# A change to a kernel

A Trainium2 kernel in raw Bass. Each change is traced through the code before it is run; then its result is given, and at the end why.

## The inputs

From the reference program:

~~~python
kernel_name = 'mk_vit_tower_d1_tok_img256_r4_ccaee5'
~~~

The reference program's inputs, by name, type and shape:

~~~text
x: float32 [4, 64, 56, 56]
L0_tok_w1: float32 [192, 64]
L0_tok_b1: float32 [192]
L0_tok_w2: float32 [64, 64]
L0_tok_b2: float32 [64]
L0_tok_pos_emb: float32 [7, 7]
L0_attn_Wq: float32 [64, 64]
L0_attn_Wk: float32 [64, 64]
L0_attn_Wv: float32 [64, 64]
L0_ffn_Wr: float32 [64, 8]
L0_ffn_br: float32 [8]
L0_ffn_W1: float32 [8, 64, 128]
L0_ffn_b1: float32 [8, 128]
L0_ffn_W2: float32 [8, 128, 64]
L0_ffn_b2: float32 [8, 64]
L0_ffn_gamma: float32 [64]
L0_ffn_beta: float32 [64]
~~~

## The kernel

This version passes the check below. Parts that the changes do not touch are left out, as marked.

~~~python
import math
import numpy as np
import concourse.bass as bass
from concourse import mybir
from contextlib import ExitStack
F32 = mybir.dt.float32
F16 = mybir.dt.float16
BF16 = mybir.dt.bfloat16
I32 = mybir.dt.int32
LOW = F16
ALU = mybir.AluOpType
ACT = mybir.ActivationFunctionType
AX = mybir.AxisListType
B, C, HT = 4, 64, 56
WS, NH = 4, 8
WT = WS * WS
# ... lines 17 to 19 left out
TILES = -(-NTOK // 128)
UT = 5
UPB = TILES // UT
UNITS = B * UPB
UP = UT * 4
UC = UP * WT
UTOK = UT * 128
HF = UTOK // 2
NE, NF = 8, 128
EPS = 1e-5
RW = HT + 2
RAWW = 6 + HT * RW + 2
KC = 512
NKC = 3
UPRIGHT = 12
# ... lines 35 to 41 stand in the diff
def constants():
    p = np.arange(128)
    c = np.zeros((128, C_END), np.float32)
    c[:, C_ID:C_ID + 128] = np.eye(128)
# ... lines 46 to 51 stand in the diff
    for t in range(TILES):
        for q in range(128):
            pair = 4 * t + q // 32
            if pair >= NPAIR:
                continue
            wi, wj = pair // (NW // 2), 2 * (pair % (NW // 2)) + q % 32 // 16
            qi, qj = q % WT // WS, q % WS
            for k in range(WT):
                ki, kj = k // WS, k % WS
                if (wi == NW - 1 and (qi >= half) != (ki >= half)) or (wj == NW - 1 and (qj >= half) != (kj >= half)):
                    edge[q, t, k] = -1e30
    c[:, C_EDGE:C_EDGE + TILES * WT] = edge.reshape(128, -1)
# ... lines 64 to 71 stand in the diff
        def sb(name, shape, dt=F32):
            return ctx.enter_context(nc.sbuf_tensor(name, shape, dt))
        def sem(name):
            return ctx.enter_context(nc.semaphore(name))
        two = ctx.enter_context(nc.psum_tensor("banks34", [128, 1024], F32))
        bank = [two[:, 512 * (i - 3):512 * (i - 3) + 512] if i in (3, 4) else ctx.enter_context(nc.psum_tensor(f"bank{i}", [128, 512], F32)) for i in range(8)]
        xw = sb("xw", [128, UNITS * UC])
        x3 = xw[:, :].rearrange("p (t c) -> p t c", c=C)
        h = sb("h", [128, B * TILES, C])
        xv = sb("xv", [128, B * TILES, C])
        xt = sb("xt", [128, B * TILES * 128], F16)
        cs = sb("cs", [128, C_END])
        id16 = sb("id16", [128, 128], F16)
        bias = sb("bias", [128, TILES, WT])
        wt = sb("wt", [128, W_END])
        posq = wt[:, W_POS:W_POS + WT]
        valid = sb("valid", [128, UT])
# ... lines 89 to 95 stand in the diff
        scr = sb("scr", [128, 22300])
        at = [0]
        def cut(n, dt=F32):
            words = n if dt in (F32, I32) else -(-n // 2)
            a = scr[:, at[0]:at[0] + words]
            at[0] += words
            assert at[0] <= 22300, at[0]
            return a if dt == F32 else a.bitcast(dt)
        raw = [cut(RAWW) for _ in range(2)]
        qb = [cut(UP * 32).rearrange("p (n q) -> p n q", q=32) for _ in range(2)]
# ... lines 106 to 114 stand in the diff
        ots = cut(384)
        xnu = cut(UTOK, F16).rearrange("p (t c) -> p t c", c=128)
        ln_s = sb("ln_s", [128, 8 * UT])
        ln_c = sb("ln_c", [128, UT * C])
        ln_q = sb("ln_q", [128, UT * C])
# ... lines 120 to 123 left out
        p32 = [cut(UTOK) for _ in range(NP)]
        qh = [cut(UTOK, F16) for _ in range(3)]
        ql = [cut(UTOK, F16) for _ in range(3)]
# ... lines 127 to 129 left out
        mxk = [cut(UT * (2 * NKC + 1)).rearrange("p (t k) -> p t k", k=2 * NKC + 1) for _ in range(2)]
        mq = cut(UT)
        zm = cut(UT * C, F16).rearrange("p (t c) -> p t c", c=C)
        xt3 = [cut(384) for _ in range(2)]
        hs = [[cut(UTOK) for _ in range(2)] for _ in range(2)]
        y1 = cut(UT * C)
        yo = [cut(UT * C).rearrange("p (t c) -> p t c", c=C) for _ in range(2)]
        y2 = [cut(UT * C) for _ in range(2)]
        w2f = ln_q[:, 0:C]
# ... lines 139 to 141 left out
        pick = [cut(128) for _ in range(NE)]
# ... lines 143 to 149 left out
        ln_c3 = [ln_c[:, :], cut(UT * C)]
# ... lines 151 to 155 left out
        an = sb("an", [128, 128])
# ... lines 157 to 162 left out
        ones = sb("ones", [128, 128])
        S = {n: sem(n) for n in (
# ... lines 165 to 168 left out
            "band_ordered",
# ... lines 170 to 172 left out
            "setup_done",
            "buffers_zeroed",
            "queries_projected",
            "keys_projected",
            "values_projected",
# ... lines 178 to 191 stand in the diff
            "win_out_picked",
            "win_out_transposed",
            "win_out_t_copied",
            "projection_ready",
            "residual_ready",
            "variance_ready",
            "root_ready",
            "tokens_normed",
            "tokens_transposed",
            "tokens_t_copied",
# ... lines 202 to 240 left out
        class Chain:
            def __init__(self, eng, name):
                self.eng, self.sem, self.n = eng, S[name], 0
            def __call__(self, ins, lag=0, meanwhile=None):
                self.n += 1
                ins.then_inc(self.sem, 1)
                if meanwhile:
# ... lines 248 to 253 stand in the diff
            return ap.to_broadcast(shape)
        def tk(ap, c=C):
            return ap.rearrange("p (t c) -> p t c", c=c)
        def unit_tiles(u):
            return slice(u * UT, u * UT + UT)
        PAIRS = UT * NKC
        def global_order():
# ... lines 261 to 264 left out
            for g, n in enumerate(per_group):
# ... lines 266 to 268 left out
            def pairs(n):
                got = []
                for _ in range(min(n, len(queue))):
# ... lines 272 to 276 left out
            work = [("Q", 0, 0), ("Q", 0, 1)] + [("M", 0, n) for n in range(PAIRS)] + [("L", 0, 0)]
            work += [("Q", 1, 0), ("Q", 1, 1), ("T", 0, 0), ("T", 0, 1)]
            for g in range(UNITS * GROUPS):
# ... lines 280 to 287 left out
                if r == 0 and j >= 1:
                    work += [("F", j - 1, 0)]
                work += [("V", j, GROUP * r + k) for k in range(GROUP)]
                work += pairs(per_group[g] - 1)
            return work + [("F", UNITS - 1, 0)]
# ... lines 293 to 296 left out
        def bank_order():
            free = {k: 0 for k in (0, 1, 2, 3, 5, 6, 7)}
            pe, reader, choice = 0, {"exp": 0, "max": 0}, {}
            for kind, i, n in global_work:
                if kind == "V":
                    pe += 526
                for part in range(WRITES[kind]):
# ... lines 304 to 310 left out
                    choice[kind, i, n, part] = k
            return choice
        bank_of = bank_order()
        job_of, njobs = {}, 0
        for kind, i, n in global_work:
# ... lines 316 to 322 stand in the diff
        def bands_needed(u):
            b, s_ = u // UPB, u % UPB
            return NW * b + min(NW, -(-UP * (s_ + 1) // (NW // 2)))
        def band_rows(u):
            s_ = u % UPB
            return list(range(8 * UT * s_ // NW, min(NW, 8 * UT * (s_ + 1) // NW)))
# ... lines 329 to 331 left out
        def out_bank(kind, i, n, part=0):
            return bank[bank_of[kind, i, n, part]]
# ... lines 334 to 341 left out
        def _(sp):
# ... lines 343 to 353 left out
            sp.dma_start(wt[:, :], wts).then_inc(S["win_weights_loaded"], 16)
# ... lines 355 to 363 left out
            for b in range(2, B):
                sp.wait_ge(S["band_ordered"], NW * (b - 1))
# ... lines 366 to 388 left out
        def _(g):
            ch = Chain(g, "gpsimd_chain")
            for b in range(B):
                ch(g.memset(xw[:, b * UPB * UC + NPAIR * WT:(b + 1) * UPB * UC], 0.0))
            ch(g.memset(ones[:, :], 1.0))
            ch(g.memset(nhalf[:, :], -0.5))
            ch(g.memset(valid[:, :], 1.0))
            ch(g.memset(valid[64:128, UT - 1:UT], 0.0))
            ch(g.memset(xv[:, :, 63:64], 1.0))
            ch(g.memset(xv.rearrange("p (b t) c -> p b t c", b=B)[64:128, :, TILES - 1, 63:64], 0.0))
            g.wait_ge(S["consts_loaded"], 16)
            g.tensor_copy(id16[:, :], ident).then_inc(S["setup_done"], 1)
            g.wait_ge(S["setup_done"], 1)
# ... lines 402 to 408 left out
            def order(b, wi):
                band = raw[b % 2][:, 6 + wi * WS * RW:6 + (wi + 1) * WS * RW].rearrange("p (i c) -> p i c", c=RW)
                src = band[:, :, 0:56].rearrange("p i (m q) -> p m i q", q=8)[:, :, :, 0:4]
                at0 = b * UPB * UC + wi * (NW // 2) * WT
                dst = xw[:, at0:at0 + (NW // 2) * WT].rearrange("p (m i q) -> p m i q", i=WS, q=WS)
                g.tensor_copy(dst, src).then_inc(S["band_ordered"], 1)
                g.wait_ge(S["band_ordered"], NW * b + wi + 1)
            def s_shift(u):
                g.wait_ge(S["scores_max_ready"], 2 * u + 2)
# ... lines 418 to 428 stand in the diff
                g.tensor_tensor(y, var, nhalf[:, :], ALU.pow).then_inc(S["root_ready"], 1)
            wrap(0, 0, HEAD_ROWS)
            for wi in range(NW):
                if wi == HEAD_ROWS // WS - 1:
                    wrap(0, HEAD_ROWS)
                order(0, wi)
                if wi == 5:
                    g.wait_ge(S["win_weights_loaded"], NW1)
                    g.tensor_tensor(bias[:, :, :], cs[:, C_EDGE:C_EDGE + TILES * WT].rearrange("p (t k) -> p t k", k=WT),
# ... lines 438 to 452 stand in the diff
                    if b < B:
                        if s_ == 0:
# ... lines 455 to 460 stand in the diff
                g.wait_ge(S["expert_input_ready"], i + 1)
                hu = h[:, unit_tiles(i), :]
                ch(g.tensor_tensor(hu, hu, bc(ber[:, :].rearrange("p (o c) -> p o c", o=1), [128, UT, C]), ALU.add))
            g.wait_ge(S["glob_weights_loaded"], NW2)
            for i in range(UNITS - 2):
                root(UNITS + i, ln_s[:, :])
                add_beta(i)
            root(2 * UNITS - 2, ln_s[:, :])
            add_beta(UNITS - 2)
            root(2 * UNITS - 1, ln_s[:, :])
            add_beta(UNITS - 1)
            def out_rest(u):
                g.wait_ge(S["out_normed"], u + 1)
                y3 = tk(y2[u % 2])
                ch(g.tensor_tensor(y3, y3, bc(gar[:, :].rearrange("p (o c) -> p o c", o=1), [128, UT, C]), ALU.mult))
                if u >= 2:
                    g.wait_ge(S[f"tokens_out{u % 2}"], 16 * (u // 2))
                g.tensor_tensor(yo[u % 2], y3, h[:, unit_tiles(u), :], ALU.add).then_inc(S["out_ready"], 1)
                g.wait_ge(S["out_ready"], u + 1)
            def add_second_bias(u):
                g.wait_ge(S["expert_input_transposed"], u + 1)
                g.wait_ge(S["second_weights_ready"], 2 * (u // UPB) + 2)
                x3u = x3[:, unit_tiles(u), :]
                g.tensor_tensor(x3u, x3u, bc(b2s[:, u // UPB, :].rearrange("p (o c) -> p o c", o=1), [128, UT, C]), ALU.add).then_inc(S["residual_biased"], 1)
            add_second_bias(0)
            add_second_bias(1)
            for u in range(UNITS):
                root(2 * UNITS + u, ln_s3[u % 2])
# ... lines 489 to 494 left out
        def _(a):
            ch = Chain(a, "scalar_chain")
            a.dma_start(cs[:, :], cst).then_inc(S["consts_loaded"], 16)
# ... lines 498 to 500 left out
            def out_t_copy(u):
                a.wait_ge(S["win_out_transposed"], u + 1)
                if u >= 1:
                    a.wait_ge(S["projection_ready"], u)
                a.activation(ots, bank[7][:, 0:384], ACT.Copy).then_inc(S["win_out_t_copied"], 1)
            def place_queries(u):
                a.wait_ge(S["queries_projected"], u + 1)
                if u >= 2:
                    a.wait_ge(S["win_scores_ready"], u - 1)
                for hf in range(2):
                    r = slice(64 * hf, 64 * hf + 64)
                    a.activation(qb[u % 2][r, :, 16 * hf:16 * hf + 16], halves(bank[0][r, 0:UC]), ACT.Identity,
                                 bias=bqs[r, :], scale=float(1 / math.sqrt(C / NH))).then_inc(S["queries_placed"], 1)
            def probs_t_copy(u):
                a.wait_ge(S["probs_transposed"], u + 1)
                if u >= 1:
                    a.wait_ge(S["win_out_ready"], u)
                a.activation(pts.rearrange("p n (w k) -> p n w k", k=WT)[:, :, 0::2, :],
                             two[:, 0:UTOK].rearrange("p (n w k) -> p n w k", w=2, k=WT), ACT.Copy).then_inc(S["probs_t_copied"], 1)
            def bias_keys(u):
# ... lines 521 to 523 left out
                a.activation(kk, bank[1][:, 0:UC], ACT.Identity, bias=bkc).then_inc(S["keys_biased"], 1)
            def win_exp(u):
                a.wait_ge(S["scores_shifted"], u + 1)
                if u >= 1:
                    a.wait_ge(S["probs_transposed"], u)
                a.activation(pn, s1, ACT.Exp).then_inc(S["win_exp_ready"], 1)
# ... lines 530 to 540 stand in the diff
                    a.wait_ge(S["win_out_ready"], u - 1)
                for q in range(4):
# ... lines 543 to 552 stand in the diff
            a.wait_ge(S["product_part_ready"], 3)
            a.wait_ge(S["window_phase_done"], 1)
            def q_high(i, hf):
                if i >= 3 and hf == 0:
                    a.wait_ge(S["energies_ready"], 2 * TILES * (i - 2))
                a.wait_ge(S["job_computed"], job_of["Q", i, hf, 0] + 1)
                a.activation(qh[i % 3][:, HF * hf:HF * hf + HF], out_bank("Q", i, hf)[:, 0:HF], ACT.Copy).then_inc(S["query_high"], 1)
            def unnorm(i):
# ... lines 561 to 563 left out
                for hf in range(2):
                    r = slice(64 * hf, 64 * hf + 64)
                    a.activation(un[r, HF * hf:HF * hf + HF], bank[4][r, 0:HF], ACT.Copy).then_inc(S["sums_copied"], 1)
            def exponentials(i, k):
# ... lines 568 to 572 left out
                for hf in range(2):
                    a.wait_ge(S["energies_ready"], 2 * g + hf + 1)
                    a.activation(p32[g % NP][:, HF * hf:HF * hf + HF], out_bank("E", i, k, hf)[:, 0:HF], ACT.Exp, scale=sc[:, 1:2]).then_inc(S["exp_ready"], 1)
            for kind, i, n in global_work:
                if kind == "Q":
                    q_high(i, n)
                elif kind == "E":
                    exponentials(i, n)
            unnorm(UNITS - 1)
            def pick_expert(n, e0, e1):
                for e in range(e0, e1):
# ... lines 584 to 586 left out
                    a.activation(pick[e], ident, ACT.Copy, scale=cf[:, m:m + 1]).then_inc(S["diagonal_ready"], 1)
# ... lines 588 to 593 left out
            for u in range(UNITS):
# ... lines 595 to 597 left out
                a.activation(xt3[u % 2], bank[0][:, 0:384], ACT.Copy).then_inc(S["expert_input_t_copied"], 1)
# ... lines 599 to 616 left out
                a.dma_start(dst, src).then_inc(S["out_stored"], 16)
        @block.tensor
        def _(t):
            t.wait_ge(S["win_weights_loaded"], NW1)
# ... lines 621 to 627 stand in the diff
            def queries(u):
                if u >= 3:
# ... lines 630 to 647 stand in the diff
                    t.wait_ge(S["values_placed"], 4 * u)
                for j in range(4):
                    for q in range(4):
                        at = C_REP + 32 * j
                        l = t.matmul(bank[3 + j // 2][32 * q:32 * q + 32, j % 2 * 160:j % 2 * 160 + 160].rearrange("p (n c) -> p n c", c=16),
                                     cs[:, at:at + 32], v2.rearrange("p (n c) -> p n c", c=C)[:, :, 16 * q:16 * q + 16], start=True, stop=True)
                l.then_inc(S["values_repeated"], 1)
            def scores(u):
# ... lines 656 to 669 stand in the diff
                l.then_inc(S["probs_transposed"], 1)
            def weighted_values(u):
                t.wait_ge(S["probs_t_copied"], u + 1)
                t.wait_ge(S["values_placed"], 4 * u + 4)
                t.wait_ge(S["queries_placed"], 2 * min(u + 3, UNITS))
                if u >= 1:
                    t.wait_ge(S["win_out_picked"], u)
                for p in range(UP):
# ... lines 678 to 690 stand in the diff
            def project(u):
                t.wait_ge(S["win_out_t_copied"], u + 1)
                for j in range(3):
                    l = t.matmul(bank[7][:, 128 * j:128 * j + 128], ots[:, 128 * j:128 * j + 128], w2b, start=True, stop=True)
# ... lines 695 to 701 stand in the diff
                    dst = bank[2][:, :].bitcast(F16)[:, i * 128:i * 128 + 128]
                    if u % UPB * UT + i < UPRIGHT:
                        l = t.transpose(dst, xnu[:, i, :], id16[:, :])
                    else:
                        t.transpose(dst[0:64], xnu[:, i, 64:128], id16[:, :])
# ... lines 707 to 714 stand in the diff
            t.wait_ge(S["glob_weights_centred"], 3)
            t.wait_ge(S["tokens_t_copied"], UNITS)
            t.matmul(bank[2][:, 0:128], wq2[:, :], wk2[:, :], start=True, stop=True).then_inc(S["glob_products_ready"], 1)
            t.transpose(bank[3][:, 0:64], wv2[:, :], cs[0:64, C_ID:C_ID + 64]).then_inc(S["glob_products_ready"], 1)
            t.wait_ge(S["product_part_ready"], 3)
            t.wait_ge(S["window_phase_done"], 1)
            t.wait_ge(S["tokens_t_copied"], UNITS)
            last_exp, last_use = {}, {}
            def freed(kind, i, n, part=0):
                k = bank_of[kind, i, n, part]
# ... lines 725 to 728 left out
                last_exp[k], last_use[k] = (2 * (i * TILES + n) + part + 1, 0) if kind == "E" else (0, job_of[kind, i, n, part] + 1)
# ... lines 730 to 736 left out
            def q_max(i, n):
                tt, kc = n // NKC, n % NKC
# ... lines 739 to 741 left out
                for side in range(2):
                    r = slice(64 * side, 64 * side + 64)
                    c0 = (i // UPB * TILES + UPRIGHT * side) * 128 + kc * KC
                    t.matmul(pair[side][:, 0:KC], qh[i % 3][r, tt * 128:tt * 128 + 128], xt[r, c0:c0 + KC], start=True, stop=True).then_inc(S["job_computed"], 1)
# ... lines 746 to 751 left out
            def max_rows(i, hf):
                t.wait_ge(S["maxima_ready"], i + 1)
                bk_ = freed("T", i, hf)
                for c0 in (0, 128, 256):
                    lo = hf * HF + c0
                    n = min(128, HF - c0)
                    while n > 0:
                        tt, p0 = lo // 128, lo % 128
# ... lines 760 to 820 left out
            t.matmul(bank[6][0:B, 32:32 + NE], ones[0:B, 0:B], rt[0:B, 0:NE], start=True, stop=True).then_inc(S["router_step_tensor"], 1)
            keep_warm(bank[2], 36)
            t.wait_ge(S["router_step_vector"], 3)
            t.matmul(bank[6][:, 64:64 + 4 * B * NE], ones[0:B, :], cf[0:B, :], start=True, stop=True).then_inc(S["router_step_tensor"], 1)
# ... lines 825 to 878 left out
        def _(v_):
            v = v_
            ch = Chain(v, "vector_chain")
            NORM = 6
            def norm_stage(n, j, src, dst, masked, signal=None, meanwhile=None):
                s, m, q, var, y = (ln_s[:, k * UT:(k + 1) * UT] for k in range(5))
                c3, q3 = tk(ln_c[:, :]), tk(ln_q[:, :])
                if j == 0:
                    ch(v.tensor_reduce(s, src, AX.X, ALU.add), 0, meanwhile)
                    ch(v.tensor_scalar(m, s, 1.0 / C, None, ALU.mult), 0, meanwhile)
                elif j == 1:
                    ch(v.tensor_tensor(c3, src, bc(m.rearrange("p (t o) -> p t o", o=1), [128, UT, C]), ALU.subtract), 0, meanwhile)
                elif j == 2:
                    ch(v.tensor_tensor(q3, c3, c3, ALU.mult), 0, meanwhile)
                elif j == 3:
                    ch(v.tensor_reduce(q, q3, AX.X, ALU.add), 0, meanwhile)
                elif j == 4:
                    v.tensor_scalar(var, q, 1.0 / C, EPS, ALU.mult, ALU.add).then_inc(S["variance_ready"], 1)
                else:
                    v.wait_ge(S["root_ready"], n + 1)
                    if masked:
                        ch(v.tensor_tensor(y, y, valid[:, :], ALU.mult))
                    n = dst.shape[-1]
                    l = v.tensor_tensor(dst, c3[:, :, 0:n], bc(y.rearrange("p (t o) -> p t o", o=1), [128, UT, n]), ALU.mult)
                    if signal is None:
                        ch(l)
                    else:
                        l.then_inc(signal, 1)
            def split(src, dst, n):
                ch(v.tensor_copy(dst[:, :, 0:n], src[:, :, 0:n]))
                return v.tensor_tensor(dst[:, :, C:C + n], src[:, :, 0:n], dst[:, :, 0:n], ALU.subtract)
            ch(v.memset(o, 0.0))
            ch(v.memset(pts, 0.0))
            ch(v.memset(v2, 0.0))
            ch(v.memset(xnu[:, :, :], 1.0))
# ... lines 914 to 926 stand in the diff
                for i, n in ((0, 4), (1, 1)):
                    dst = s1[:, 512 * i:512 * i + 128 * n].rearrange("p (t h k) -> p t h k", h=NH, k=WT)
                    src = bank[5 + i][:, 0:128 * n].rearrange("p (t h k) -> p t h k", h=NH, k=WT)
# ... lines 930 to 948 stand in the diff
                v.tensor_reduce(mx, s1.rearrange("p (n k) -> p n k", k=WT), AX.X, ALU.max).then_inc(S["scores_max_ready"], 1)
            def residual(u):
                v.wait_ge(S["projection_ready"], u + 1)
# ... lines 952 to 1002 stand in the diff
                    l = v.tensor_scalar(wgt[:, 64 * hf:64 * hf + 64], wgt[:, 64 * hf:64 * hf + 64], wgt[:, 63:64], None, ALU.subtract)
                    if hf:
                        ch(l)
# ... lines 1006 to 1008 left out
            ch(v.tensor_tensor(wvx[:, 64:66], cs[:, C_ID + 63:C_ID + 65], cs[:, C_ID + 127:C_ID + 129], ALU.add))
            ch(v.tensor_copy(an[:, :], bank[2][:, 0:128]))
            v.tensor_reduce(sc[:, 0:1], an[:, :], AX.X, ALU.max, apply_absolute_value=True).then_inc(S["product_max_ready"], 1)
            v.wait_ge(S["product_max_ready"], 2)
            ch(v.tensor_scalar(sc[:, 1:2], sc[:, 1:2], 1e-30, None, ALU.max))
            ch(v.reciprocal(sc[:, 2:3], sc[:, 1:2]))
            ch(v.tensor_scalar(an[:, :], an[:, :], sc[:, 2:3], None, ALU.mult))
            for j in range(3):
                v.tensor_copy(a3[:, j, :], an[:, :]).then_inc(S["product_part_ready"], 1)
                if j < 2:
                    v.wait_ge(S["product_part_ready"], j + 1)
                    ch(v.tensor_tensor(an[:, :], an[:, :], a3[:, j, :], ALU.subtract))
            v.wait_ge(S["tokens_t_copied"], UNITS)
            v.wait_ge(S["win_out_ready"], UNITS)
# ... lines 1023 to 1025 left out
            def q_low(i, hf):
                v.wait_ge(S["query_high"], 2 * i + hf + 1)
                c = slice(HF * hf, HF * hf + HF)
                v.tensor_tensor(ql[i % 3][:, c], out_bank("Q", i, hf)[:, 0:HF], qh[i % 3][:, c], ALU.subtract).then_inc(S["job_used"], 1)
            def k_max(i, n, side):
# ... lines 1031 to 1034 left out
                v.tensor_reduce(mxk[i % 2][:, n // NKC, k:k + 1], out_bank("M", i, n, side)[:, 0:KC], AX.X, ALU.max).then_inc(S["job_used"], 1)
# ... lines 1036 to 1039 left out
            def q_shift(i, n):
                v.wait_ge(S["job_computed"], job_of["T", i, n, 0] + 1)
                c = slice(HF * n, HF * n + HF)
                v.tensor_tensor(qh[i % 3][32:64, c], out_bank("T", i, n)[32:64, 0:HF], qh[i % 3][32:64, c], ALU.add).then_inc(S["job_used"], 1)
            def top(i):
# ... lines 1045 to 1048 left out
                v.tensor_scalar(zm[:, :, 63:64], mq.rearrange("p (t o) -> p t o", o=1), -1.0, None, ALU.mult).then_inc(S["maxima_ready"], 1)
            def close(i):
# ... lines 1051 to 1058 left out
                hu = h[:, unit_tiles(i), :]
# ... lines 1060 to 1089 left out
            v.tensor_scalar(acc3t[0:64, :], bank[4][0:64, 384:384 + B], 1.0 / NTOK, None, ALU.mult).then_inc(S["router_step_vector"], 1)
# ... lines 1091 to 1093 left out
            def softmax(src, dst, k):
                ch(v.tensor_reduce(R(2, 1), src, AX.X, ALU.max))
                v.tensor_scalar(R(3), src, R(2, 1), None, ALU.subtract).then_inc(S["logits_shifted"], 1)
# ... lines 1097 to 1115 left out
            v.tensor_scalar(R(17, 2), R(10)[:, 0:2], R(10)[:, 0:1], None, ALU.subtract).then_inc(S["logits_shifted"], 1)
# ... lines 1117 to 1137 left out
            for e in range(NE):
                v.tensor_scalar(pick1[e], ident, cf[:, NE + e:NE + e + 1], None, ALU.mult).then_inc(S["diagonal_ready_vector"], 1)
# ... lines 1140 to 1144 left out
            def choose(n):
# ... lines 1146 to 1154 left out
                v.tensor_scalar(w2s[:, n, :], w2p, gt, None, ALU.mult).then_inc(S["second_weights_ready"], 1)
            choose(0)
            choose(1)
            def norm_tail(u):
                y = ln_s3[u % 2][:, 4 * UT:5 * UT]
                v.wait_ge(S["root_ready"], 2 * UNITS + u + 1)
# ... lines 1161 to 1164 left out
            for u in range(UNITS):
# ... lines 1166 to 1175 left out
                c3, q3 = tk(ln_c3[u % 2]), tk(ln_q[:, :])
                ch(v.tensor_reduce(s, y3, AX.X, ALU.add))
                ch(v.tensor_scalar(m, s, 1.0 / C, None, ALU.mult))
                ch(v.tensor_tensor(c3, y3, bc(m.rearrange("p (t o) -> p t o", o=1), [128, UT, C]), ALU.subtract))
                ch(v.tensor_tensor(q3, c3, c3, ALU.mult))
                if u >= 1:
                    norm_tail(u - 1)
                ch(v.tensor_reduce(q, q3, AX.X, ALU.add))
                v.tensor_scalar(var, q, 1.0 / C, EPS, ALU.mult, ALU.add).then_inc(S["variance_ready"], 1)
            norm_tail(UNITS - 1)
_W = ["x", "wts", "Wq", "Wk", "Wv", "Wr", "br", "W1", "b1_t", "W2", "fb2", "gamma", "beta", "cst"]
def kernel(**i):
    import concourse.bacc as bacc
    from concourse.bass_utils import run_bass_kernel_spmd as run
    a = {k: np.asarray(v) for k, v in i.items()}
    w1 = a["L0_tok_w1"].reshape(C, 3, C)
    b1 = a["L0_tok_b1"].reshape(C, 3)
    he = np.arange(C).reshape(C // NH, NH).T.reshape(-1)
    wts = np.zeros((128, W_END), a["x"].dtype)
    for hf in range(2):
        r = slice(64 * hf, 64 * hf + 64)
        for c, m in ((W_Q, w1[:, 0]), (W_K, w1[:, 1]), (W_O, a["L0_tok_w2"])):
            wts[r, c + 64 * hf:c + 64 * hf + 64] = m.T
        wts[r, W_BQ], wts[r, W_BK] = b1[:, 0], b1[:, 1]
# ... lines 1200 to 1206 stand in the diff
    given = {
        "x": a["x"], "wts": wts, "Wq": a["L0_attn_Wq"], "Wk": a["L0_attn_Wk"], "Wv": a["L0_attn_Wv"],
        "Wr": a["L0_ffn_Wr"], "br": a["L0_ffn_br"].reshape(1, NE), "W1": a["L0_ffn_W1"], "b1_t": a["L0_ffn_b1"].T, "W2": a["L0_ffn_W2"],
        "fb2": a["L0_ffn_b2"], "gamma": a["L0_ffn_gamma"].reshape(1, C), "beta": a["L0_ffn_beta"].reshape(1, C), "cst": constants(),
# ... lines 1211 to 1213 left out
    for name in _W:
        arrays[f"in_{name}"] = np.ascontiguousarray(given[name])
# ... lines 1216 to 1221 left out
~~~

## The check

Each version is built for the chip and then run in the instruction-level simulator with its race detector on. The run must end, and the outputs must be finite and agree with the reference within bounds. A version can fail by a data race, a semaphore race, a deadlock, NaN or inf, wrong values, a read of memory that it has not written, or a refusal by the build. The simulator fills memory that was never written with NaN and refuses most reads of bytes that still belong to an earlier tile.

## Change 1, to the kernel above

~~~diff
--- before.py
+++ after.py
@@ -35,7 +35,7 @@
 REST = NTOK - 128 * UPRIGHT - KC * NKC
 CAPACITY = float(math.ceil(B * NTOK * 1.25 / NE))
 HEAD_ROWS = 20
-C_ID, C_REP, C_HEAD, C_EDGE = 0, 128, 256, 264
+C_ID, C_REP, C_HEAD, C_BLOCK, C_EDGE = 0, 128, 256, 264, 272
 C_RANK = C_EDGE + TILES * WT
 C_DIAG = C_RANK + NE
 C_END = C_DIAG + B
@@ -46,6 +46,7 @@
     m = np.arange(32)
     for j in range(4):
         c[:, C_REP + 32 * j:C_REP + 32 * j + 32] = (p[:, None] // 64 == m[None] // WT) & (p[:, None] % 64 // WT == j) & (p[:, None] % WT == m[None] % WT)
+    c[:, C_BLOCK:C_BLOCK + NH] = p[:, None] // WT == np.arange(NH)[None]
     c[:, C_HEAD:C_HEAD + NH] = p[:, None] % NH == np.arange(NH)[None]
     half = WS // 2
     edge = np.zeros((128, TILES, WT), np.float32)
@@ -64,8 +65,8 @@
     c[:, C_RANK:C_RANK + NE] = NE - np.arange(NE)[None]
     c[:, C_DIAG:C_DIAG + B] = p[:, None] == np.arange(B)[None]
     return c
-W_Q, W_K, W_V, W_O, W_BV, W_B2, W_POS, W_BQ, W_BK = 0, 128, 256, 384, 512, 576, 640, 656, 657
-W_END = 658
+W_Q, W_K, W_V, W_O, W_BV, W_B2, W_POS, W_BQ, W_BK = 0, 128, 256, 384, 512, 513, 577, 593, 594
+W_END = 595
 def vit_tower(nc, x, wts, Wq, Wk, Wv, Wr, br, W1, b1_t, W2, fb2, gamma, beta, cst, out, tok):
     ctx = ExitStack()
     with ctx:
@@ -89,7 +90,7 @@
         nhalf = sb("nhalf", [128, UT])
         wqb, wkb, wvb, w2b = (wt[:, c:c + 128] for c in (W_Q, W_K, W_V, W_O))
         bqc, bkc = wt[:, W_BQ:W_BQ + 1], wt[:, W_BK:W_BK + 1]
-        bvr, b2r = wt[:, W_BV:W_BV + C], wt[:, W_B2:W_B2 + C]
+        bvc, b2r = wt[0:C, W_BV:W_BV + 1], wt[:, W_B2:W_B2 + C]
         bqs = sb("bqs", [128, 1])
         acc3 = sb("acc3", [128, B - 1, C])
         ident = cs[:, C_ID:C_ID + 128]
@@ -106,9 +107,9 @@
         km = cut(UP * 128).rearrange("p (n h k) -> p n h k", h=NH, k=WT)
         v2 = cut(2 * UC)
         kk = cut(UC)
-        vb = [cut(2 * UP * C).rearrange("p (n c) -> p n c", c=C) for _ in range(2)]
+        vb = [cut(2 * UP * (C + NH)).rearrange("p (n c) -> p n c", c=C + NH) for _ in range(2)]
         s1 = cut(UTOK)
-        mx, den, rden = (cut(UT * NH) for _ in range(3))
+        mx, rden = (cut(UT * NH) for _ in range(2))
         pn = cut(UTOK)
         pts = cut(UP * 3 * WT).rearrange("p (n k) -> p n k", k=3 * WT)
         o = cut(6 * C)
@@ -178,14 +179,17 @@
             "queries_placed",
             "keys_biased",
             "key_head_masked",
-            "values_biased",
+            "values_copied",
             "values_repeated",
+            "value_bias_ready",
+            "value_bias_projected",
+            "tokens_scaled",
+            "tokens_high",
             "values_placed",
             "win_scores_ready",
             "scores_max_ready",
             "scores_shifted",
             "win_exp_ready",
-            "win_probs_ready",
             "probs_transposed",
             "probs_t_copied",
             "win_out_ready",
@@ -248,6 +252,12 @@
                     meanwhile()
                 if self.n > lag:
                     self.eng.wait_ge(self.sem, self.n - lag)
+            def mark(self, ins):
+                self.n += 1
+                ins.then_inc(self.sem, 1)
+                return self.n
+            def done(self, n):
+                self.eng.wait_ge(self.sem, n)
         def halves(ap):
             return ap.rearrange("p (n q) -> p n q", q=WT)
         def bc(ap, shape):
@@ -316,7 +326,7 @@
             for part in range(0 if kind == "E" else WRITES[kind]):
                 job_of[kind, i, n, part] = njobs
                 njobs += 1
-        STAGES = 6
+        STAGES = 8
         def unit_of(it, stage):
             u = it - stage
             return u if 0 <= u < UNITS else None
@@ -418,11 +428,21 @@
                 s = s1.rearrange("p (n k) -> p n k", k=WT)
                 g.tensor_tensor(s, s, bc(mx.rearrange("p (n o) -> p n o", o=1), [128, UT * NH, WT]), ALU.subtract).then_inc(S["scores_shifted"], 1)
                 g.wait_ge(S["scores_shifted"], u + 1)
-            def p_norm(u):
-                g.wait_ge(S["win_exp_ready"], 2 * u + 2)
-                g.tensor_tensor(pn.rearrange("p (n k) -> p n k", k=WT), pn.rearrange("p (n k) -> p n k", k=WT),
-                                bc(rden.rearrange("p (n o) -> p n o", o=1), [128, UT * NH, WT]), ALU.mult).then_inc(S["win_probs_ready"], 1)
-                g.wait_ge(S["win_probs_ready"], u + 1)
+            def scale_tokens(u):
+                y = ln_s[:, 4 * UT:5 * UT]
+                g.wait_ge(S["root_ready"], u + 1)
+                if u % UPB == UPB - 1:
+                    ch(g.tensor_tensor(y, y, valid[:, :], ALU.mult))
+                xvu = xv[:, unit_tiles(u), 0:63]
+                g.tensor_tensor(xvu, tk(ln_c[:, :])[:, :, 0:63], bc(y.rearrange("p (t o) -> p t o", o=1), [128, UT, 63]), ALU.mult).then_inc(S["tokens_scaled"], 1)
+                if u >= 1:
+                    g.wait_ge(S["tokens_transposed"], u)
+                if u % UPB == UPB - 1:
+                    ch(g.tensor_copy(xnu[:, :, 63:128:64], bc(valid[:, :].rearrange("p (t o) -> p t o", o=1), [128, UT, 2])))
+                elif u % UPB == 0 and u:
+                    ch(g.tensor_copy(xnu[:, :, 63:128:64], ones[:, 0:2 * UT].rearrange("p (t o) -> p t o", o=2)))
+                g.wait_ge(S["tokens_scaled"], u + 1)
+                g.tensor_copy(xnu[:, :, 0:63], xvu).then_inc(S["tokens_high"], 1)
             def root(n, stats):
                 var, y = (stats[:, k * UT:(k + 1) * UT] for k in (3, 4))
                 g.wait_ge(S["variance_ready"], n + 1)
@@ -438,15 +458,6 @@
                                     bc(posq.rearrange("p (o k) -> p o k", o=1), [128, TILES, WT]), ALU.add).then_inc(S["setup_done"], 1)
                     g.wait_ge(S["setup_done"], 2)
             for it in range(UNITS + STAGES):
-                u = unit_of(it, 5)
-                if u is not None:
-                    root(u, ln_s[:, :])
-                u = unit_of(it, 3)
-                if u is not None:
-                    p_norm(u)
-                u = unit_of(it, 2)
-                if u is not None:
-                    s_shift(u)
                 u = unit_of(it, 1)
                 if u is not None:
                     b, s_ = u // UPB + 1, u % UPB
@@ -455,6 +466,13 @@
                             wrap(b)
                         for wi in range(3 * s_, min(NW, 3 * s_ + 3)):
                             order(b, wi)
+                u = unit_of(it, 2)
+                if u is not None:
+                    s_shift(u)
+                u = unit_of(it, 5)
+                if u is not None:
+                    root(u, ln_s[:, :])
+                    scale_tokens(u)
             g.wait_ge(S["product_max_ready"], 1)
             g.partition_all_reduce(sc[:, 1:2], sc[:, 0:1], 128, bass.bass_isa.ReduceOp.max).then_inc(S["product_max_ready"], 1)
             def add_beta(i):
@@ -530,11 +548,6 @@
             def tokens_t_copy(u):
                 a.wait_ge(S["tokens_transposed"], u + 1)
                 a.activation(xt[:, u * UTOK:(u + 1) * UTOK], bank[2][:, :].bitcast(F16)[:, 0:UTOK], ACT.Copy).then_inc(S["tokens_t_copied"], 1)
-            def out_copy(u):
-                a.wait_ge(S["win_out_ready"], u + 1)
-                if u >= 1:
-                    a.wait_ge(S["win_out_transposed"], u)
-                a.activation(o[:, 0:UT * C], bank[0][:, 0:UT * C], ACT.Copy).then_inc(S["win_out_picked"], 1)
             def place_values(u):
                 a.wait_ge(S["values_repeated"], u + 1)
                 if u >= 2:
@@ -543,10 +556,19 @@
                     r = slice(32 * q, 32 * q + 32)
                     a.activation(vb[u % 2][r, :, 16 * q:16 * q + 16].rearrange("p (i n) c -> p i n c", i=2),
                                  two[r, :].rearrange("p (i n) -> p i n", i=2)[:, :, 0:UC].rearrange("p i (n c) -> p i n c", c=16), ACT.Copy).then_inc(S["values_placed"], 1)
+            def copy_values(u):
+                a.wait_ge(S["values_projected"], u + 1)
+                if u >= 1:
+                    a.wait_ge(S["values_repeated"], u)
+                for odd in range(2):
+                    r = slice(64 * odd, 64 * odd + 64)
+                    a.activation(v2[r].rearrange("p (n k c) -> p n k c", k=2, c=8)[:, :, odd, :],
+                                 bank[2][r, 0:UC].rearrange("p (n c) -> p n c", c=8), ACT.Copy).then_inc(S["values_copied"], 1)
             a.wait_ge(S["buffers_zeroed"], 1)
+            a.activation(an[0:C, :], ones[0:C, :], ACT.Copy, scale=bvc).then_inc(S["value_bias_ready"], 1)
             for it in range(UNITS + STAGES):
-                for stage, work in ((4, out_t_copy), (1, place_queries), (3, probs_t_copy), (1, bias_keys), (2, win_exp),
-                                    (5, tokens_t_copy), (3, out_copy), (1, place_values)):
+                for stage, work in ((3, win_exp), (7, tokens_t_copy), (1, bias_keys), (2, place_values), (1, copy_values),
+                                    (4, out_t_copy), (3, probs_t_copy), (1, place_queries)):
                     u = unit_of(it, stage)
                     if u is not None:
                         work(u)
@@ -621,7 +643,10 @@
             t.wait_ge(S["consts_loaded"], 16)
             t.wait_ge(S["setup_done"], 1)
             t.wait_ge(S["buffers_zeroed"], 1)
+            t.wait_ge(S["value_bias_ready"], 1)
+            t.matmul(bank[7][:, 0:C], an[0:C, :], w2b[0:C, 0:C], start=True, stop=True).then_inc(S["value_bias_projected"], 1)
             def keys(u):
+                t.wait_ge(S["band_ordered"], bands_needed(u))
                 if u >= 1:
                     t.wait_ge(S["keys_biased"], u)
                 t.matmul(bank[1][:, 0:UC], wkb, xw[:, u * UC:(u + 1) * UC], start=True, stop=True).then_inc(S["keys_projected"], 1)
@@ -630,18 +655,17 @@
                     t.wait_ge(S["win_out_picked"], u - 2)
                 t.matmul(bank[0][:, 0:UC], wqb, xw[:, u * UC:(u + 1) * UC], start=True, stop=True).then_inc(S["queries_projected"], 1)
             def values_of_unit(u):
-                t.wait_ge(S["band_ordered"], bands_needed(u))
-                if u >= 1:
-                    t.wait_ge(S["values_biased"], 2 * u)
-                if u >= 5:
-                    t.wait_ge(S["tokens_t_copied"], u - 4)
+                if u >= 1:
+                    t.wait_ge(S["values_copied"], 2 * u)
+                if u >= 6:
+                    t.wait_ge(S["tokens_t_copied"], u - 5)
                 for j in range(UT):
                     for odd in range(2):
                         l = t.matmul(bank[2][64 * odd:64 * odd + 64, C * j:C * j + C], xw[:, u * UC + 64 * j:u * UC + 64 * j + 64],
                                      wvb[:, C * odd:C * odd + C], start=True, stop=True)
                 l.then_inc(S["values_projected"], 1)
             def repeat_values(u):
-                t.wait_ge(S["values_biased"], 2 * u + 2)
+                t.wait_ge(S["values_copied"], 2 * u + 2)
                 if u >= 2:
                     t.wait_ge(S["probs_t_copied"], u - 1)
                 if u >= 1:
@@ -656,14 +680,16 @@
                 t.wait_ge(S["queries_placed"], 2 * u + 2)
                 t.wait_ge(S["key_head_masked"], 8 * u + 8)
                 if u >= 1:
-                    t.wait_ge(S["scores_max_ready"], 2 * u)
+                    t.wait_ge(S["scores_max_ready"], 2 * u - 1)
                 for p in range(UP):
                     tt, q = p // 4, p % 4
                     l = t.matmul(bank[5 + tt // 4][32 * q:32 * q + 32, tt % 4 * 128:tt % 4 * 128 + 128],
                                  qb[u % 2][:, p, :], km[:, p, :, :], start=True, stop=True)
                 l.then_inc(S["win_scores_ready"], 1)
             def probs_turn(u):
-                t.wait_ge(S["win_probs_ready"], u + 1)
+                t.wait_ge(S["win_exp_ready"], u + 1)
+                if u >= 1:
+                    t.wait_ge(S["probs_t_copied"], u)
                 t.wait_ge(S["values_placed"], 4 * min(u + 2, UNITS))
                 for i in range(UT):
                     l = t.transpose(bank[3 + i // 4][:, i % 4 * 128:i % 4 * 128 + 128], pn[:, i * 128:i * 128 + 128], ident)
@@ -678,13 +704,12 @@
                     tt, q = p // 4, p % 4
                     w0 = 10 * q + 2 * tt
                     for w in range(2):
-                        l = t.matmul(bank[0][32 * q:32 * q + 32, tt * C:tt * C + C], pts[:, p, WT * w:WT * w + 2 * WT], vb[u % 2][:, w0 + w, :],
+                        l = t.matmul(bank[0][32 * q:32 * q + 32, tt * (C + NH):(tt + 1) * (C + NH)], pts[:, p, WT * w:WT * w + 2 * WT], vb[u % 2][:, w0 + w, :],
                                      start=w == 0, stop=w == 1)
                 l.then_inc(S["win_out_ready"], 1)
             def out_turn(u):
                 t.wait_ge(S["win_out_picked"], u + 1)
-                if u >= 1:
-                    t.wait_ge(S["residual_ready"], u)
+                t.wait_ge(S["residual_ready"], u + 1)
                 for j in range(3):
                     l = t.transpose(bank[7][:, 128 * j:128 * j + 128], o[:, 128 * j:128 * j + 128], ident)
                 l.then_inc(S["win_out_transposed"], 1)
@@ -695,7 +720,7 @@
                 l.then_inc(S["projection_ready"], 1)
             def tokens_turn(u):
                 t.wait_ge(S["tokens_normed"], u + 1)
-                t.wait_ge(S["values_biased"], 2 * min(u + 5, UNITS))
+                t.wait_ge(S["values_copied"], 2 * min(u + 6, UNITS))
                 if u >= 1:
                     t.wait_ge(S["tokens_t_copied"], u)
                 for i in range(UT):
@@ -707,8 +732,8 @@
                         l = t.transpose(dst[64:128], xnu[:, i, 0:64], id16[:, :])
                 l.then_inc(S["tokens_transposed"], 1)
             for it in range(UNITS + STAGES):
-                for stage, work in ((1, keys), (1, queries), (3, probs_turn), (4, project), (5, tokens_turn), (3, weighted_values),
-                                    (1, repeat_values), (0, values_of_unit), (1, scores), (3, out_turn)):
+                for stage, work in ((4, out_turn), (1, queries), (3, probs_turn), (0, keys), (6, tokens_turn), (4, project),
+                                    (1, repeat_values), (3, weighted_values), (1, scores), (0, values_of_unit)):
                     u = unit_of(it, stage)
                     if u is not None:
                         work(u)
@@ -914,13 +939,20 @@
             for b_ in qb:
                 ch(v.memset(b_, 0.0))
             ch(v.memset(vb[0], 0.0))
-            v.memset(vb[1], 0.0).then_inc(S["buffers_zeroed"], 1)
+            ch(v.memset(vb[1], 0.0))
             v.wait_ge(S["consts_loaded"], 16)
+            for n, b_ in enumerate(vb):
+                l = v.tensor_copy(b_[:, :, C:C + NH], bc(cs[:, C_BLOCK:C_BLOCK + NH].rearrange("p (o h) -> p o h", o=1), [128, 2 * UP, NH]))
+                if n == 0:
+                    ch(l)
+            l.then_inc(S["buffers_zeroed"], 1)
             v.wait_ge(S["win_weights_loaded"], NW1)
+            v.wait_ge(S["value_bias_projected"], 1)
+            v.tensor_tensor(b2r, bank[7][:, 0:C], b2r, ALU.add).then_inc(S["residual_ready"], 1)
             def biased_scores(u):
                 v.wait_ge(S["win_scores_ready"], u + 1)
                 if u >= 1:
-                    v.wait_ge(S["win_exp_ready"], 2 * u)
+                    v.wait_ge(S["win_exp_ready"], u)
                 if u == 0:
                     v.wait_ge(S["setup_done"], 2)
                 t0 = u % UPB * UT
@@ -930,19 +962,10 @@
                     bb = bc(bias[:, t0 + 4 * i:t0 + 4 * i + n, :].rearrange("p t (o k) -> p t o k", o=1), [128, n, NH, WT])
                     l = v.tensor_tensor(dst, src, bb, ALU.add)
                     if i == 0:
-                        ch(l, 1)
+                        part = ch.mark(l)
                     else:
                         l.then_inc(S["scores_max_ready"], 1)
-                return ch.n
-            def bias_values(u):
-                v.wait_ge(S["values_projected"], u + 1)
-                if u >= 1:
-                    v.wait_ge(S["values_repeated"], u)
-                for odd in range(2):
-                    r = slice(64 * odd, 64 * odd + 64)
-                    v.tensor_tensor(v2[r].rearrange("p (j n k c) -> p j n k c", j=UT, k=2, c=8)[:, :, :, odd, :],
-                                    bank[2][r, 0:UC].rearrange("p (j n c) -> p j n c", j=UT, c=8),
-                                    bc(bvr[r].rearrange("p (o n c) -> p o n c", o=1, c=8), [64, UT, 8, 8]), ALU.add).then_inc(S["values_biased"], 1)
+                return part
             def score_max(u, part):
                 v.wait_ge(S["vector_chain"], part)
                 v.wait_ge(S["scores_max_ready"], 2 * u + 1)
@@ -952,51 +975,72 @@
                 hu = h[:, unit_tiles(u), :]
                 v.tensor_tensor(hu, bank[7][:, 0:UT * C].rearrange("p (t c) -> p t c", c=C),
                                 bc(b2r.rearrange("p (o c) -> p o c", o=1), [128, UT, C]), ALU.add).then_inc(S["residual_ready"], 1)
-            def scaled_tokens(u):
+            def out_scale(u):
+                v.wait_ge(S["win_out_ready"], u + 1)
+                sums = bank[0][:, 0:UT * (C + NH)].rearrange("p (t c) -> p t c", c=C + NH)
+                return ch.mark(v.reciprocal(tk(rden, NH), sums[:, :, C:C + NH]))
+            def normed_out(u, scaled):
+                sums = bank[0][:, 0:UT * (C + NH)].rearrange("p (t c) -> p t c", c=C + NH)
+                if u >= 1:
+                    v.wait_ge(S["win_out_transposed"], u)
+                ch.done(scaled)
+                v.tensor_tensor(o[:, 0:UT * C].rearrange("p (t h d) -> p t h d", h=NH, d=8), sums[:, :, 0:C].rearrange("p t (h d) -> p t h d", d=8),
+                                bc(rden.rearrange("p (t h o) -> p t h o", h=NH, o=1), [128, UT, NH, 8]), ALU.mult).then_inc(S["win_out_picked"], 1)
+            def low_tokens(u):
+                v.wait_ge(S["tokens_high"], u + 1)
                 xvu = xv[:, unit_tiles(u), 0:63]
-                norm_stage(u, NORM - 1, h[:, unit_tiles(u), :], xvu, u % UPB == UPB - 1)
-                if u >= 1:
-                    v.wait_ge(S["tokens_transposed"], u)
-                if u % UPB == UPB - 1:
-                    ch(v.tensor_copy(xnu[:, :, 63:128:64], bc(valid[:, :].rearrange("p (t o) -> p t o", o=1), [128, UT, 2])))
-                elif u % UPB == 0 and u:
-                    ch(v.tensor_copy(xnu[:, :, 63:128:64], ones[:, 0:2 * UT].rearrange("p (t o) -> p t o", o=2)))
-                split(xvu, xnu, 63).then_inc(S["tokens_normed"], 1)
+                v.tensor_tensor(xnu[:, :, C:C + 63], xvu, xnu[:, :, 0:63], ALU.subtract).then_inc(S["tokens_normed"], 1)
             def head_key(u, hh):
                 v.tensor_scalar(km[:, :, hh, :], halves(kk), cs[:, C_HEAD + hh:C_HEAD + hh + 1], None, ALU.mult).then_inc(S["key_head_masked"], 1)
+            s_, m_, q_, var_ = (ln_s[:, k * UT:(k + 1) * UT] for k in range(4))
+            c3_, q3_ = tk(ln_c[:, :]), tk(ln_q[:, :])
             for it in range(UNITS + STAGES):
-                us, un_, uk, uh, ux = (unit_of(it, z) for z in (2, 1, 1, 4, 5))
+                uo, us, ul, ux, uk = (unit_of(it, z) for z in (4, 2, 5, 6, 1))
+                def masks(h0):
+                    if uk is not None:
+                        if h0 == 0:
+                            v.wait_ge(S["keys_biased"], uk + 1)
+                            if uk >= 1:
+                                v.wait_ge(S["win_scores_ready"], uk)
+                        for hh in range(h0, h0 + 2):
+                            head_key(uk, hh)
+                if uo is not None:
+                    scaled = out_scale(uo)
+                if ul is not None:
+                    hu = h[:, unit_tiles(ul), :]
+                    v.wait_ge(S["residual_ready"], ul + 2)
+                    summed = ch.mark(v.tensor_reduce(s_, hu, AX.X, ALU.add))
+                if uo is not None:
+                    normed_out(uo, scaled)
                 if us is not None:
                     part = biased_scores(us)
-                if un_ is not None:
-                    bias_values(un_)
+                if ul is not None:
+                    ch.done(summed)
+                    meant = ch.mark(v.tensor_scalar(m_, s_, 1.0 / C, None, ALU.mult))
                 if ux is not None:
-                    scaled_tokens(ux)
+                    low_tokens(ux)
+                if ul is not None:
+                    ch.done(meant)
+                    if ul >= 1:
+                        v.wait_ge(S["tokens_scaled"], ul)
+                    centred = ch.mark(v.tensor_tensor(c3_, hu, bc(m_.rearrange("p (t o) -> p t o", o=1), [128, UT, C]), ALU.subtract))
                 if us is not None:
                     score_max(us, part)
-                if uh is not None:
-                    residual(uh)
-                heads = list(range(NH)) if uk is not None else []
-                def next_key(n=1):
-                    if len(heads) == NH:
-                        v.wait_ge(S["keys_biased"], uk + 1)
-                        if uk >= 1:
-                            v.wait_ge(S["win_scores_ready"], uk)
-                    for hh in heads[0:n]:
-                        head_key(uk, hh)
-                    del heads[0:n]
-                if uh is not None:
-                    hu = h[:, unit_tiles(uh), :]
-                    v.wait_ge(S["residual_ready"], uh + 1)
-                    for j in range(NORM - 1):
-                        norm_stage(uh, j, hu, None, False, None, next_key)
-                next_key(NH)
-                if us is not None:
-                    v.wait_ge(S["win_exp_ready"], 2 * us + 1)
-                    if us >= 1:
-                        v.wait_ge(S["win_probs_ready"], us)
-                    ch(v.tensor_reduce(den, pn.rearrange("p (n k) -> p n k", k=WT), AX.X, ALU.add))
-                    v.reciprocal(rden, den).then_inc(S["win_exp_ready"], 1)
+                masks(0)
+                if ul is not None:
+                    ch.done(centred)
+                    squared = ch.mark(v.tensor_tensor(q3_, c3_, c3_, ALU.mult))
+                masks(2)
+                if ul is not None:
+                    ch.done(squared)
+                    summed = ch.mark(v.tensor_reduce(q_, q3_, AX.X, ALU.add))
+                masks(4)
+                if ul is not None:
+                    ch.done(summed)
+                    v.tensor_scalar(var_, q_, 1.0 / C, EPS, ALU.mult, ALU.add).then_inc(S["variance_ready"], 1)
+                masks(6)
+                if uo is not None:
+                    residual(uo)
             v.wait_ge(S["glob_weights_loaded"], NW2)
             for wgt in (wq2, wk2, wv2):
                 for hf in (1, 0):
@@ -1200,7 +1244,7 @@
         heads = w1[he, 2].T.reshape(C, 4, 2, 8)
         for odd in range(2):
             wts[r, W_V + 64 * odd + 32 * hf:W_V + 64 * odd + 32 * hf + 32] = heads[:, :, odd].reshape(C, 32)
-            wts[64 * odd:64 * odd + 64, W_BV + 32 * hf:W_BV + 32 * hf + 32] = b1[he, 2].reshape(4, 2, 8)[:, odd].reshape(32)
+    wts[0:C, W_BV] = b1[he, 2]
     wts[:, W_B2:W_B2 + C] = a["L0_tok_b2"]
     for q in range(WT):
         wts[q::WT, W_POS:W_POS + WT] = a["L0_tok_pos_emb"][3 - q // WS:7 - q // WS, 3 - q % WS:7 - q % WS].reshape(-1)
~~~

### Trace

1. The hunks in order.
 - `constants` gains `C_BLOCK` at 264..272, and `C_EDGE` moves to 272.
 - `wts` shrinks: `W_BV` becomes one column (512), `W_END` 595. `bvc` replaces `bvr`.
 - `vb` grows to 72 columns per window, and `den` goes.
 - Semaphores: `values_biased` and `win_probs_ready` leave; `values_copied`, `value_bias_ready`, `value_bias_projected`, `tokens_scaled` and `tokens_high` arrive.
 - `Chain` gains `mark`/`done`. `STAGES` becomes 8.
 - GpSimd: `p_norm` goes, `scale_tokens` arrives, the loop is reordered.
 - ScalarE: `out_copy` goes, `copy_values` and an `an` activation arrive, stages are reordered.
 - TensorE: a bias matmul into bank 7, moved waits, 72-column outputs in bank 0, a new stage order.
 - VectorE: block columns written in `vb`, `b2r` updated, `out_scale`, `normed_out`, `low_tokens`, a spread-out norm.
 - Host: `W_BV` is filled as a column.

2. Constants and space. HT=56 gives NW=14, NPAIR=98, TILES=25, UPB=5, UNITS=20, UP=20, UC=320. `W_B2` is 513..577, `W_POS` 577..593, then 593 and 594, so nothing overlaps. The visible first-phase cuts come to 6512+1280+2560+640+320+5760+640+80+640+960+384+384+320 = 20480 words, under the 22300 asserted.

3. Is the un-normalised softmax right? `vb[:, :, C:C+NH]` holds `p // WT == h`, so column 64+h of the product sums head h's exponentials. Five tiles of 72 give 360 columns, inside one 512-word bank. The row maximum was subtracted, so each sum is at least about 1. `place_values` writes only columns 0..63, leaving the block intact. `reciprocal` has one PSUM input, and `normed_out` has one PSUM and one SBUF input, which is legal.

4. Does moving the value bias keep the values? Probabilities sum to one, so bv passes through as `an.T @ w2b[0:C, 0:C]`. `b1[he, 2]` is in the channel order that the old bias used after `v2`'s interleave. `b2r` then carries both biases. The arithmetic closes.

5. Bank 2, middle trip. `tokens_turn(u)` at it=u+6 follows `values_of_unit(u+5)` and waits `values_copied` 2(u+6). `values_of_unit(u+6)` then waits `tokens_t_copied` u+1. That copy is ScalarE stage 7, it=u+7, preceded there only by `win_exp(u+4)`, whose scores came from TensorE at it=u+5. No cycle. The last copy, u=19, falls at it=26, inside range(28).

6. Bank 0. `queries(u)` waits `win_out_picked` u-2, which covers `weighted_values(u-3)`, the last one issued before it. `weighted_values(u)` waits `queries_placed` 2(u+3) and `win_out_picked` u. `normed_out(u-1)` comes early in VectorE's it=u+3. Banks 3 and 4: `probs_turn(u)` waits `values_placed` 4(u+2), and `repeat_values(u)` waits `probs_t_copied` u-1. Both hold for u=0, 5 and 19.

7. Bank 7. The bias matmul is read by the `b2r` add, which raises `residual_ready` to 1. `out_turn(u)` waits u+1, so u=0 waits for that add and u=1 for `residual(0)`. The norm waits `ul + 2`, matching the shifted count.

8. `scores(u)` now waits only `scores_max_ready` 2u-1, the second add of unit u-1. Is bank 5's first add covered? `masks` of unit u follow `score_max(u-1, part)`, which waits `vector_chain` for that add, and `scores(u)` waits `key_head_masked` 8u+8. Closed.

9. Norm buffers. `centred` of unit u waits `tokens_scaled` u, so GpSimd has finished reading `ln_c` and, through `root`, `var`. `scale_tokens` waits `tokens_transposed` u before writing `xnu`. `low_tokens` waits `tokens_high` u+1. Columns 63 and 127 are chained before `tokens_high`. `rden` is safe because `residual(u-1)` already depends on `win_out_picked`.

10. Bands. `keys(5)` needs 17; GpSimd orders batch 1 bands 0..2 at it=1. Unit 6 needs 20 and gets 6 bands by it=2. No shortage. `s_shift`, `root` and `scale_tokens` depend on VectorE's same trip, which waits only for GpSimd's previous trip.

11. The new ScalarE prologue: `a.activation(an[0:C, :], ones[0:C, :], ACT.Copy, scale=bvc).then_inc(S["value_bias_ready"], 1)`. Who writes its inputs? `ones` is written by GpSimd, `ch(g.memset(ones[:, :], 1.0))`, which raises `gpsimd_chain`. `bvc` is in `wt`, filled by the sync queue's DMA that raises `win_weights_loaded`.

12. What does ScalarE wait for before it? The printed line is `a.wait_ge(S["buffers_zeroed"], 1)`. Its increment comes from VectorE after memsets of its own buffers, `v.wait_ge(S["consts_loaded"], 16)` and the two block copies. VectorE's `win_weights_loaded` wait comes after that increment, and VectorE has waited for nothing from GpSimd. `consts_loaded` is raised by ScalarE's own DMA. So `buffers_zeroed` carries neither the `ones` memset nor the `wt` load.

13. Could TensorE's waits help? It waits `setup_done` 1 and `win_weights_loaded`, but those guard the matmul after `an` is written, not the activation. The Trainium skill's architecture overview says engines run in parallel and synchronise only through semaphores, so GpSimd's early issue orders nothing here. GpSimd first clears four `xw` pads. Three ScalarE lines after the `cs` DMA are left out. They may hold the weight wait, since `bqs` must be made somewhere, but no earlier ScalarE work shown needed `ones` or `setup_done`.

14. Weighing. Layout, arithmetic, bank reuse and the pipeline's waits close. What stays open is the `ones` read, and possibly `bvc`: a write on GpSimd and a read on ScalarE with no printed semaphore path between them. The detector would report this as a data race at the start, even where timing makes the value right. The forecast is a data race on `ones`, with the reserve that the left-out ScalarE lines could supply an order.

Verdict before the run: it fails with a data race (chance of passing: 46 in 100).

### Result

The version failed with a data race.

~~~text
RaceCondition: Single-core race (core 0)
READ(ones) without proper synchronization with prior op WRITE(ones) which is Pool instruction #9, but this READ is only synchronized with Pool instructions through #4.
Prior Instruction I-215 :  PL Memset wait:S[gpsimd_chain]>=4 out=[dt.float32@ones_set:[[128, 128], [1, 128]]] mode=Const constant=1065353216  update:S[gpsimd_chain]++1
Current Instruction I-910 : ACT Activation wait:S[buffers_zeroed]>=1 out=[dt.float32@an_set:[[128, 64], [1, 128]]] in=[dt.float32@ones_set:[[128, 64], [1, 128]], 0, dt.float32@wt_set+512:[[595, 64], [1, 1]], 0] func=ActivationFunctionType.Copy  update:S[value_bias_ready]++1
~~~

## Trying a fix

Steps 11 to 13 found it: ACT I-910 reads `ones` after `buffers_zeroed` only, while Pool #9, I-215, writes it; the read is ordered through Pool #4 alone. A repair can supply Pool's later `setup_done`, and a printed weight wait for `bvc`, whose order otherwise rests on left-out lines.

~~~diff
--- before.py
+++ after.py
@@ -566,4 +566,6 @@
                                  bank[2][r, 0:UC].rearrange("p (n c) -> p n c", c=8), ACT.Copy).then_inc(S["values_copied"], 1)
             a.wait_ge(S["buffers_zeroed"], 1)
+            a.wait_ge(S["setup_done"], 1)
+            a.wait_ge(S["win_weights_loaded"], NW1)
             a.activation(an[0:C, :], ones[0:C, :], ACT.Copy, scale=bvc).then_inc(S["value_bias_ready"], 1)
             for it in range(UNITS + STAGES):
~~~

GpSimd waits on `gpsimd_chain` after the `ones` memset and raises `setup_done` later, so count 1 carries that write. The `NW1` wait covers `bvc`. Neither closes a cycle: the `id16` copy needs only the `consts_loaded` DMA, which ScalarE issued earlier, and the weights come from the sync queue. The second `setup_done` increment follows GpSimd's wait for the first. The remaining risk is a fault in the long reordered pipeline that the early stop hid; its printed waits close. Chance of passing: 83 in 100.

The patched version failed with a data race.

~~~text
RaceCondition: Serialization hazard (Pool instruction with Q7 core 4 reading SBUF partitions 64-79 then Pool instruction with Q7 core 0 reading SBUF partitions 64-79): the earlier instruction is Pool instruction #55 and engine Pool is only synchronized with Pool instructions through #54 when the current instruction issues; two Q7 cores both reading, or both writing, the same 16 SBUF partitions at the same time can corrupt data and hang the Pool engine (seen on trn2 hardware). Make the Pool engine wait for the earlier instruction's completion before it issues the current one.
Earlier instruction:
I-315 :  PL TensorCopy wait:S[tokens_scaled]>=1 out=[dt.float16@scr_set+40320:[[44600, 128], [128, 5], [1, 63]]] in=[dt.float32@xv_set:[[6400, 128], [64, 5], [1, 63]]]  update:S[tokens_high]++1
Current instruction:
[cut]
~~~

### A second try, on top of the first

The first fault is gone: `ones` is no longer named, and another one that it hid now shows. Earlier instruction I-315, Pool #55, is the copy from `xv` into `xnu` in `scale_tokens(0)`, since it waits for `tokens_scaled` 1. It raises `tokens_high`, for which VectorE's `low_tokens` waits, but GpSimd does not. Pool is synchronised with itself only through #54. In I-315, which starts at partition 0, core 4 reads partitions 64-79; in the current instruction core 0 reads them, so that one starts at partition 64. Its text is cut; it is likely in the partly left-out `wrap`. The change added this copy as the only printed Pool instruction of the window loop with no Pool wait before the next trip. A wait for `tokens_high` at the end of `scale_tokens` covers whatever follows, for every unit.

~~~diff
--- before.py
+++ after.py
@@ -444,4 +444,5 @@
                 g.wait_ge(S["tokens_scaled"], u + 1)
                 g.tensor_copy(xnu[:, :, 0:63], xvu).then_inc(S["tokens_high"], 1)
+                g.wait_ge(S["tokens_high"], u + 1)
             def root(n, stats):
                 var, y = (stats[:, k * UT:(k + 1) * UT] for k in (3, 4))
~~~

The copy raises `tokens_high` once per unit, so after unit u the count is u + 1, and Pool cannot issue its next instruction before the copy completes. The copy needs nothing further from another engine, so no cycle arises. The scale and the pad copies all start at partition 0, where the cores keep their own partitions, and `root_ready` is already waited for. A later fault, hidden until now, remains the risk. Chance of passing: 85 in 100.

The patched version passed the check.

The run confirms that both reported races are gone; a need for the `NW1` wait is not proven, and nothing was run on a chip. The patch cures the faults. The last wait gives up overlap between each `tokens_high` copy and later Pool work. Placing the other instruction in `wrap` was a guess at left-out lines. The first try's "its printed waits close" was false: Pool had no `tokens_high` wait.

## Why change 1 failed

An engine may read a buffer that another engine wrote only after a semaphore that carries its writer's completion. The rule comes from the first message and from the Trainium skill's architecture overview: engines synchronise only through semaphores. Before the change ScalarE's first window work waited for TensorE's products, and TensorE had waited for `setup_done`; the new prologue runs ahead of both.

A chip has the same unordered read. If ScalarE came first, `an` would hold stale data and the bias folded into `b2r` would be wrong. GpSimd's early issue makes that unlikely but does not exclude it (not run).

The second fault has its own rule, from the second message and the Trainium skill's GPSIMD page: consecutive Pool instructions are no barrier between Q7 cores. Where two instructions start at different partitions, different cores may serve the same 16 partitions; where both instructions read, or both write, them, Pool must wait for the first one's completion. VectorE's wait for `tokens_high` would supply that only if Pool then waited, directly or through another engine, for something that VectorE raises after it. Before the change VectorE wrote `xnu` in this loop, and the Pool work that went, `p_norm`, ended with its own wait on `win_probs_ready`.

The trace in hindsight. Steps 11 and 12 decided the first fault: the writer of `ones` and the lack of any GpSimd event behind `buffers_zeroed`. Step 13 rightly refused to close it on early issue, though it had to allow for three left-out ScalarE lines; the first message settles that doubt for `ones`. The second suspicion, `bvc`, is not reported, but the patched version waits for the weights there. Step 9 checked that `low_tokens` waits for `tokens_high`, and that holds; the trace did not ask whether GpSimd itself waits for that copy, and the weighing in step 14 that the pipeline's waits close was too wide. Recounted, 20480 words, 360 columns and the band counts 17 and 20 hold.

To carry over. When a new prologue instruction reads a buffer set by another engine, follow the semaphore it waits on back to its increment and check that the writer's completion lies behind it. A wait that covers a third engine's memsets does not cover the writer's, unless that engine had itself waited for the writer before its increment. When work moves to GpSimd, check also that GpSimd has waited for its earlier instructions, directly or through another engine, before one in which a different Q7 core serves the same 16 partitions.
